# A change to a kernel

A Trainium2 kernel in raw Bass. Each change is traced through the code before it is run; then its result is given, and at the end why.

## The inputs

The reference program's inputs, by name, type and shape:

~~~text
x: float32 [32, 64, 128]
ctx_1024: float32 [32, 64, 128]
mask_BxS2_bf1: bool [32, 64]
L0_xattn_sa_wq: float32 [128, 1024]
L0_xattn_sa_bq: float32 [1024]
L0_xattn_sa_wk: float32 [128, 1024]
L0_xattn_sa_bk: float32 [1024]
L0_xattn_sa_wv: float32 [128, 1024]
L0_xattn_sa_bv: float32 [1024]
L0_xattn_sa_wo: float32 [1024, 128]
L0_xattn_sa_bo: float32 [128]
L0_xattn_ca_wq: float32 [128, 1024]
L0_xattn_ca_bq: float32 [1024]
L0_xattn_ca_wk: float32 [128, 1024]
L0_xattn_ca_bk: float32 [1024]
L0_xattn_ca_wv: float32 [128, 1024]
L0_xattn_ca_bv: float32 [1024]
L0_xattn_ca_wo: float32 [1024, 128]
L0_xattn_ca_bo: float32 [128]
L0_xattn_ffn_w1: float32 [128, 512]
L0_xattn_ffn_b1: float32 [512]
L0_xattn_ffn_w2: float32 [512, 128]
L0_xattn_ffn_b2: float32 [128]
L0_xattn_ln1_g: float32 [128]
L0_xattn_ln1_b: float32 [128]
L0_xattn_ln2_g: float32 [128]
L0_xattn_ln2_b: float32 [128]
L0_xattn_ln3_g: float32 [128]
L0_xattn_ln3_b: float32 [128]
L1_xattn_Wq: float32 [128, 1024]
L1_xattn_Wk: float32 [128, 1024]
L1_xattn_Wv: float32 [128, 1024]
L1_xattn_Wo: float32 [1024, 128]
L1_xattn_ln_gamma: float32 [128]
L1_xattn_ln_beta: float32 [128]
~~~

## The kernel

This version passes the check below. Parts that the changes do not touch are left out, as marked.

~~~python
from contextlib import ExitStack
import numpy as np
import concourse.bass as bass
from concourse import mybir
ALU = mybir.AluOpType
ACT = mybir.ActivationFunctionType
F32 = mybir.dt.float32
F32R = mybir.dt.float32r
BF16 = mybir.dt.bfloat16
AX_X = mybir.AxisListType.X
B, S, E = 32, 64, 128
H, D = 16, 64
PAIRS = H // 2
UNITS = B // 2
CU = 2
CT = CU * 128
LAYERS = 3
N = LAYERS * UNITS
FFN = 512
FC = FFN // 128
HALF = PAIRS // 2
NEG = -1.0e30
BANKS = 4
FIRST, END = -2, N + 2
def projected(u):
    g = u // 2 + 1
    return g if g < N // 2 else None
def ffn_chunk(u):
    g = (u - 5) // 2
    return g if u % 2 and UNITS // 2 <= g < UNITS else None
def attends(u):
    return 0 <= u < N
def turns(u):
    return 0 <= u - 1 < N
def finishes(u):
    return 0 <= u - 2 < N
def rotary(u):
    return projected(u) is not None and projected(u) * 2 // UNITS == 2
def split_heads(u):
    return 2 * UNITS <= u < N
def heads_in_ring(u):
    return finishes(u) and u >= 2 * UNITS
def turned_in(u):
    return projected(u + 1) if u % 2 else projected(u)
def turn_in_step(g):
    return 2 * g - 3 if by_head(2 * g - 2) else 2 * g - 2
def by_head(u):
    return attends(u) and rotary(u)
def fills(u):
    heads = [("O", b, "A") for b in range(2)] if heads_in_ring(u) else []
    turn_in = [("T", 0, "AD")] if u % 2 == 0 and projected(u) is not None and not by_head(u) else []
    values = [("V", j, "A") for j in range(2)] if attends(u) else []
    probabilities = [("P", j, "A") for j in range(2)] if turns(u) else []
    result = [("Y", 0, "D")] if finishes(u) else []
    project = []
    if projected(u) is not None:
        name = "K" if u % 2 else "Q"
        for j in range(4):
            project.append((name + "r", j, "D") if rotary(u) else (name, j, "ADAA"[j]))
    late = u > 0 and u % UNITS == 0
    early, late = ([], values) if late else (values, [])
    next_in = [("T", 0, "AD")] if u % 2 and by_head(u + 1) else []
    if by_head(u):
        ffn = [("FT", 0, "AD")], [("F1", 0, "A"), ("F1", 1, "A")], [("F2", 0, "D")]
        into, inside, outof = ffn if ffn_chunk(u) is not None else ([], [], [])
        return project[:2] + heads + project[2:] + into + values + inside + result + probabilities + outof + next_in
    if ffn_chunk(u) is not None:
        k = len(project) // 2
        return heads + early[:1] + [("FT", 0, "AD")] + early[1:] + probabilities + project[:2] + [("F1", 0, "A")] \
            + project[2:k] + [("F1", 1, "D")] + project[k:] + [("F2", 0, "D")] + result + late + next_in
    if u % 2:
        return heads + early + probabilities + project + result
    k = len(project) // 2
    return heads + turn_in + early + probabilities + project[:k] + result + project[k:] + late
class Tally:
    def __init__(self, events):
        self.events = {u: [tuple(e) for e in events(u)] for u in range(FIRST, END)}
    def before(self, u):
        return sum(len(self.events[v]) for v in range(FIRST, u))
    def at(self, u, *event):
        return self.before(u) + self.events[u].index(event) + 1
FILL = Tally(lambda u: [(n, j) for n, j, _ in fills(u)])
EMPTY_A = Tally(lambda u: [(n, j) for n, j, who in fills(u) if "A" in who])
EMPTY_D = Tally(lambda u: [(n, j) for n, j, who in fills(u) if "D" in who])
ALL_FILLS = [(u, n, j, who) for u in range(FIRST, END) for n, j, who in fills(u)]
SCORED = Tally(lambda u: [()] if attends(u) else [])
SHIFTED = Tally(lambda u: [(0,), (1,)] if attends(u) and not by_head(u) else [])
EXPED = Tally(lambda u: [(0,), (1,)] if attends(u) else [])
NORMED = Tally(lambda u: [(0,), (1,)] if attends(u) else [])
WEIGHTED = Tally(lambda u: [()] if finishes(u) and not heads_in_ring(u) else [])
HEADED = Tally(lambda u: [(0,), (1,)] if finishes(u) and not heads_in_ring(u) else [])
def by_vector(u):
    return u == END - 1
def vector_steps(u):
    softmax = [("sum",), ("recip",)] + ([] if split_heads(u) else [("rinv",)]) if attends(u) else []
    ffn = [("fstat", 0), ("fstat", 1), ("fmv", 0), ("fmv", 1), ("fgain", 0), ("fgain", 1)] if ffn_chunk(u) is not None else []
    ffn_out = [("fout", 0), ("fout", 1)] if ffn_chunk(u - 1) is not None else []
    result = [("stat",), ("mv",)] if finishes(u) else []
    quick = [("gain",), ("out",)] if by_vector(u) else []
    maxima = ([("max", 0)] if split_heads(u) else [("max", 0), ("max", 1)]) if attends(u) else []
    if by_head(u):
        return maxima + ([] if split_heads(u) else [("eighth",)]) + result + ffn + ffn_out + softmax
    return maxima + softmax + ffn + result + ffn_out + quick
VSTEP = Tally(vector_steps)
LN_STEPS = ["eps", "rstd", "mr", "scaled", "norm", "gain"]
def residual_steps(u):
    return [("rbias",), ("rbo",), ("res",)] if finishes(u) and u - 2 < 2 * UNITS else []
PSTEP = Tally(lambda u: residual_steps(u)
              + ([("fres",)] if ffn_chunk(u) is not None else [])
              + ([(n, 0) for n in (LN_STEPS[:2] if by_vector(u) else LN_STEPS + ["out"])] if finishes(u) else [])
              + ([("feps",), ("frstd",)] if ffn_chunk(u) is not None else []))
ROTATED = Tally(lambda u: [(n, j) for n, j, _ in fills(u) if n[1:] == "r"])
def vector_order(u):
    emptied = [("empty", at) for at, (_, _, who) in enumerate(fills(u)) if "D" in who]
    if not attends(u):
        return (emptied[:1] + [("weights", 0), ("weights", 1)] + emptied[1:]) if u < 0 else emptied
    before = [("norm", u - 1, 0), ("norm", u - 1, 1)] if by_head(u - 1) else []
    ffn_out = [("fout", 0)] if ffn_chunk(u - 1) is not None else []
    if by_head(u):
        return [("max", 0)] + ([] if split_heads(u) else [("max", 1)]) + [("weights", 0)] + emptied[:4] + before + emptied[4:] \
            + ffn_out + [("sum", 0)]
    head = [("max", 0)] + ([] if split_heads(u) else [("max", 1)]) + before + [("shift", 0), ("shift", 1), ("weights", 0)]
    n = 1 if u % 2 == 0 and projected(u) is not None or ffn_chunk(u) is not None else 0
    return head + emptied[:n] + [("sum", 0)] + emptied[n:n + 1] + [("norm", u, 0)] + emptied[n + 1:n + 2] \
        + [("norm", u, 1)] + emptied[n + 2:] + ffn_out
def build(nc, a, out):
    ctx = ExitStack()
    with ctx:
        def sb(name, shape, dt=F32):
            return ctx.enter_context(nc.sbuf_tensor(name, shape, dt))
        def psum(name):
            return ctx.enter_context(nc.psum_tensor(name, [128, 512], F32))
        def sem(name):
            return ctx.enter_context(nc.semaphore(name))
        X = sb("X", [128, UNITS, E])
        C = sb("C", [128, UNITS, E])
        xT_hi = sb("xT_hi", [128, 2, CU, 3 * S], F32R)
        xT_lo = sb("xT_lo", [128, 2, CU, 3 * S], F32R)
        cT_hi = sb("cT_hi", [128, UNITS // CU, CU, 3 * S], F32R)
        cT_lo = sb("cT_lo", [128, UNITS // CU, CU, 3 * S], F32R)
        w_raw = [sb(f"w{n}_raw", [128, H * D]) for n in "qkv"]
        w_hi = [sb(f"w{n}_hi", [128, H * D], F32R) for n in "qkv"]
# ... lines 143 to 163 left out
        vv = sb("vv", [128, 2, 2, PAIRS, D])
        probs = sb("probs", [128, 2, H, S])
        probsT = sb("probsT", [128, 2, 512])
        headsT = sb("headsT", [128, PAIRS, 2, S])
# ... lines 168 to 192 left out
        ps_a = ctx.enter_context(nc.psum_tensor("ps_a", [128, 4, 512], F32))
# ... lines 194 to 212 left out
        bvwo_read = sem("bvwo_read")
        filled = sem("filled")
        act_emptied = sem("act_emptied")
        dve_emptied = sem("dve_emptied")
        scored = sem("scored")
        shifted = sem("shifted")
        exped = sem("exped")
        normed = sem("normed")
        weighted = sem("weighted")
        headed = sem("headed")
# ... lines 223 to 229 left out
        def weight(layer, which):
            return a[prefix[layer] + (("w" if layer < 2 else "W") + which)]
        def rows(ap):
            return ap.partition_broadcast(128)
        N_CONST = 2
        EYES, CAUSAL, W1_SPLIT = 4, 7, 9
        READY = 4
        FIRST_MASKED, FIRST_VALID, MASKED, VALID, OTHER_VALID, FOLD = 2, 5, 7, 10, 13, 17
        def parts_ready(layer, n):
            return layer + (2 if n == 0 else 1)
        def new_weights(u, after_input=False):
            if u < 0:
                return {(-2, False): (0, 0), (-2, True): (0, 1), (-1, False): (0, 2)}.get((u, after_input))
            if not after_input and UNITS - 3 <= u <= 2 * UNITS and u % UNITS in (13, 14, 0):
                return (u + 3) // UNITS, {13: 0, 14: 1, 0: 2}[u % UNITS]
            return None
        def inputs_of(g):
            layer, place = g * CU // UNITS, g % (UNITS // CU)
            x = (xT_hi[:, g % 2, :, :], xT_lo[:, g % 2, :, :])
            return x, (cT_hi[:, place, :, :], cT_lo[:, place, :, :]) if layer else x
        def by_unit(columns):
            return columns.rearrange("e (u t) -> e u t", u=CU)
        def turned(j):
            a, b = (turn[:, j % 2, k, :].rearrange("d (h t) -> d h t", h=2) for k in range(2))
            return a, b[:, ::-1, :]
        def ring(u, at):
            return ps_p[(FILL.before(u) + at) % BANKS]
        def head_bank(u, b):
            return ring(u, head_at(u) + b) if heads_in_ring(u) else ps_a[:, 2 + b, :]
        def head_at(u):
            return [n for n, _, _ in fills(u)].index("O")
        @block.sync
        def _(sp):
# ... lines 263 to 282 left out
            sp.dma_start(C[:, :, :], context).then_inc(late_loaded, 16)
            result = out.rearrange("(u b) s e -> (b s) u e", b=2)
            for u in range(1, END + 1):
                if u in (1, UNITS + 1):
# ... lines 287 to 290 left out
                if u == UNITS + 3:
                    sp.wait_ge(filled, FILL.at(UNITS + 1, "Y", 0))
                    sp.dma_start(wo[:, 0, :, :], weight(2, "o").rearrange("(p r) e -> r p e", r=128)).then_inc(wo_loaded, 16)
                done = u - 3
                if 2 * UNITS <= done < N:
# ... lines 296 to 299 left out
                    v = done % 2
                    sp.dma_start(result[:, done % UNITS:done % UNITS + 1, :], y_out[:, v:v + 1, :]).then_inc(stored[v], 16)
            for v in range(2):
                sp.wait_ge(stored[v], 16 * UNITS // 2)
        @block.tensor
        def _(pe):
            mm = nc.tensor.matmul
            def split_product(dst, w, x):
                mm(dst, w[0], x[0], start=True, stop=False)
                mm(dst, w[0], x[1], start=False, stop=False)
                return mm(dst, w[1], x[0], start=False, stop=True)
            def scores(u):
                par, v, layer = u // 2 % 2, u % 2, u // UNITS
                if by_head(u - 1):
                    pe.wait_ge(exped, EXPED.before(u))
                elif SHIFTED.before(u):
                    pe.wait_ge(shifted, SHIFTED.before(u))
                if layer == 2 and v == 0:
                    pe.wait_ge(rotated, ROTATED.before(u))
                elif v == 0:
                    pe.wait_ge(act_emptied, EMPTY_A.at(u - 1, "K", 3))
                    pe.wait_ge(dve_emptied, EMPTY_D.at(u - 1, "K", 1))
                if layer == 2:
                    if u == 2 * UNITS:
                        pe.wait_ge(setup_dve, FOLD)
                        pe.wait_ge(headed, HEADED.before(u))
                    for i in range(4):
                        for b in range(2):
# ... lines 328 to 341 left out
                    return
                for h in range(2):
                    for b in range(2):
                        of = slice(64 * h, 64 * h + 64)
                        m = mask[of, 0 if layer == 0 else 1, u % UNITS, b:b + 1, :]
                        mm(ps_a[64 * b:64 * b + 64, h ^ b, :], eye_bf[of, of], m.broadcast_to([64, 8, S]),
                           start=True, stop=False, skip_group_check=True)
                for p in range(PAIRS):
                    for h in range(2):
                        for b in range(2):
                            t = (2 * v + b) * S
                            of = slice(64 * h, 64 * h + 64)
                            last = mm(ps_a[64 * b:64 * b + 64, h ^ b, 64 * p:64 * p + 64],
                                      qT[of, par, p, t:t + S], kT[of, par, p, t:t + S],
                                      start=False, stop=True, skip_group_check=True)
                last.then_inc(scored, 1)
            def weight_values(u):
                w, last = u - 2, None
                pe.wait_ge(act_emptied, EMPTY_A.at(u - 1, "P", 1))
                if heads_in_ring(u):
                    for b in range(2):
                        bank_free(u, head_at(u) + b)
                for p in range(PAIRS):
                    for g in range(2):
                        for b in range(2):
                            c = g ^ b
                            of = slice(64 * g, 64 * g + 64)
                            q = 128 * (p % HALF) + 64 * b
                            before, last = last, mm(head_bank(u, b)[64 * c:64 * c + 64, 64 * p:64 * p + 64],
                                      vv[of, w % 2, c, p, :], probsT[of, p // HALF, q:q + 64],
                                      start=True, stop=True, skip_group_check=True)
                if heads_in_ring(u):
                    before.then_inc(filled, 1)
                    last.then_inc(filled, 1)
                else:
                    last.then_inc(weighted, 1)
            def bank_free(u, at):
                n = FILL.before(u) + at
                if n >= BANKS:
                    was_u, was_name, was_j, who = ALL_FILLS[n - BANKS]
                    if "A" in who:
                        pe.wait_ge(act_emptied, EMPTY_A.at(was_u, was_name, was_j))
                    if "D" in who:
                        pe.wait_ge(dve_emptied, EMPTY_D.at(was_u, was_name, was_j))
            def fill(u, at, name, j):
                bank = ring(u, at)
                bank_free(u, at)
                if name == "T":
                    g = turned_in(u)
                    layer, first = g * CU // UNITS, g * CU % UNITS
                    if layer == 0:
                        pe.wait_ge([first_x_loaded, second_x_loaded][g] if g < 2 else x_loaded, 16)
                    elif layer == 1:
                        pe.wait_ge(late_loaded, 32)
                        pe.wait_ge(pool_step, PSTEP.at(g * CU + 1 - UNITS + 2, "out", 0))
                    else:
                        pe.wait_ge(dve_step, VSTEP.at(g * CU + 6 - UNITS, "fout", 1))
                    for k in range(CU):
                        last = nc.tensor.transpose(bank[:, 128 * k:128 * k + 128], X[:, first + k, :], eye[:, :])
                    for k in range(CU if layer == 1 else 0):
                        last = nc.tensor.transpose(bank[:, CT + 128 * k:CT + 128 * k + 128], C[:, first + k, :], eye[:, :])
                elif name == "V":
                    if j == 0 and u % UNITS == 0:
                        pe.wait_ge(w_ready[2], parts_ready(u // UNITS, 2))
                    g, layer = u // 2, u // UNITS
                    if layer < 2:
                        pe.wait_ge(repeated, g + 1)
                    x = [s[:, u % 2, S * j:S * j + 2 * S] for s in inputs_of(g)[1]]
                    w = [s[:, :].rearrange("e (p h d) -> e p h d", h=2, d=D)[:, :, j, :] for s in (w_hi[2], w_lo[2])]
                    mm(bank[:, :], x[0], w[0], start=True, stop=False)
                    mm(bank[:, :], x[0], w[1], start=False, stop=False)
                    last = mm(bank[:, :], x[1], w[0], start=False, stop=True)
                elif name == "P":
                    pe.wait_ge(normed, NORMED.at(u - 1, j))
                    for pp in range(HALF):
                        at_head = 2 * (HALF * j + pp)
                        last = nc.tensor.transpose(bank[:, 128 * pp:128 * pp + 128],
                                                   probs[:, (u - 1) % 2, at_head:at_head + 2, :].rearrange("q h k -> q (h k)"),
                                                   eye[:, :])
                elif name[0] in "QK":
                    n_w = "QK".index(name[0])
                    g = projected(u)
                    x = [s[:, :, 0:2 * S] for s in inputs_of(g)[n_w]]
                    if j == 0:
                        pe.wait_ge(act_emptied, EMPTY_A.at(turn_in_step(g), "T", 0))
                        pe.wait_ge(dve_emptied, EMPTY_D.at(turn_in_step(g), "T", 0))
                        if g * CU % UNITS == 0:
                            pe.wait_ge(w_ready[n_w], parts_ready(g * CU // UNITS, n_w) - (1 if name == "Q" and g == 0 else 0))
                    if (name, j, g) == ("Q", 2, 0):
                        pe.wait_ge(w_ready[0], 2)
                    for k in range(2):
                        of = slice(256 * j + k, 256 * j + 256, 2) if name[1:] == "r" else slice(128 * (2 * j + k), 128 * (2 * j + k) + 128)
                        last = split_product(by_unit(bank[:, CT * k:CT * k + CT]),
                                             [s[:, of] for s in (w_hi[n_w], w_lo[n_w])], x)
                elif name == "Y":
                    if heads_in_ring(u):
                        pe.wait_ge(act_emptied, EMPTY_A.at(u, "O", 1))
                    else:
                        pe.wait_ge(headed, HEADED.at(u, 1))
# ... lines 441 to 443 left out
                    for p in range(PAIRS):
                        last = mm(bank[:, 0:E], headsT[:, p, :, :].rearrange("r b q -> r (b q)"), wo[:, layer % 2, p, :],
                                  start=(p == 0), stop=(p == PAIRS - 1))
                elif name == "FT":
                    pe.wait_ge(pool_step, PSTEP.at(u - 2, "out", 0))
                    for v in range(2):
                        k = (u - 5 + v) % 4
                        last = nc.tensor.transpose(bank[:, 128 * v:128 * v + 128], x2[:, k, :], eye[:, :])
                elif name == "F1":
                    if j == 0:
                        pe.wait_ge(setup_pool, W1_SPLIT)
                        pe.wait_ge(act_emptied, EMPTY_A.at(u, "FT", 0))
                        pe.wait_ge(dve_emptied, EMPTY_D.at(u, "FT", 0))
                    for k in range(2):
# ... lines 458 to 461 left out
                else:
                    if by_head(u):
                        pe.wait_ge(act_emptied, EMPTY_A.at(u, "F1", 1))
                    else:
                        pe.wait_ge(act_emptied, EMPTY_A.at(u, "F1", 0))
                        pe.wait_ge(dve_emptied, EMPTY_D.at(u, "F1", 1))
                    for v in range(2):
                        for c in range(FC):
                            last = mm(bank[:, E * v:E * v + E], hT[:, c, 128 * v:128 * v + 128], w2[:, c, :],
                                      start=(c == 0), stop=(c == FC - 1))
                last.then_inc(filled, 1)
            def bias_of_values():
                pe.wait_ge(bv_folded, 2)
                for layer in range(2):
                    last = mm(ps_a[:, 2 + layer, 0:E], ones, turn[:, layer, :, :].rearrange("r h d -> r (h d)")[:, 0:E],
                              start=True, stop=True)
                    last.then_inc(bvwo_done, 1)
            def keep_clock(n):
                for _ in range(n):
                    mm(ps_a[:, 0, 0:128], eye[:, :], eye[:, :], start=True, stop=True)
            pe.wait_ge(setup_pool, EYES)
            keep_clock(2)
            for u in range(FIRST, END):
# ... lines 485 to 488 left out
                if u == 2:
                    pe.wait_ge(bvwo_read, 2)
                if finishes(u) and not heads_in_ring(u):
                    weight_values(u)
                for at, (name, j, _) in enumerate(fills(u)):
                    if (name, j) == ("O", 0):
                        weight_values(u)
                    elif name != "O":
                        fill(u, at, name, j)
                    if u == FIRST and name == "T":
                        keep_clock(4)
                if u == 1:
                    bias_of_values()
        @block.scalar
        def _(act):
            def empty(u, at, name, j):
                bank = ring(u, at)
                act.wait_ge(filled, FILL.before(u) + at + 1)
                if name == "O":
                    ins = nc.scalar.activation(headsT[:, :, j, :], bank[:, :].rearrange("r (p q) -> r p q", q=S), ACT.Copy)
                elif name == "T":
                    g = turned_in(u)
                    for k, (hi, _) in enumerate(inputs_of(g)[:2 if g * CU // UNITS == 1 else 1]):
                        ins = nc.scalar.activation(hi[:, :, 0:2 * S], by_unit(bank[:, CT * k:CT * k + CT]), ACT.Copy)
                elif name == "FT":
                    ins = nc.scalar.activation(x2T_hi[:, :], bank[:, 0:CT], ACT.Copy)
                elif name == "V":
                    ins = nc.scalar.activation(vv[:, u % 2, j, :, :].rearrange("k p d -> k (p d)"), bank[:, :], ACT.Copy)
                elif name == "P":
                    ins = nc.scalar.activation(probsT[:, j, :], bank[:, :], ACT.Copy)
                elif name in ("Q", "K"):
                    g = projected(u)
                    to, bias = (qT, bq) if name == "Q" else (kT, bk)
                    for k in range(2):
                        p = 2 * j + k
                        ins = nc.scalar.activation(to[:, g % 2, p, :], bank[:, CT * k:CT * k + CT], ACT.Identity,
                                                   bias=bias[:, g * CU // UNITS, p:p + 1])
                elif name == "F1":
                    for k in range(2):
                        c = 2 * j + k
                        ins = nc.scalar.activation(hT[:, c, :], bank[:, CT * k:CT * k + CT], ACT.Relu,
                                                   bias=b1[:, c:c + 1])
                ins.then_inc(act_emptied, 1)
            def heads_out(u):
                act.wait_ge(weighted, WEIGHTED.at(u))
                for b in range(2):
                    nc.scalar.activation(headsT[:, :, b, :], head_bank(u, b).rearrange("r (p q) -> r p q", q=S), ACT.Copy)\
                      .then_inc(headed, 1)
            def exponentials(u, j):
                if by_head(u):
                    act.wait_ge(dve_step, VSTEP.at(u, "max", 0) if split_heads(u) else VSTEP.at(u, "eighth"))
                    for n in range(8 * j, 8 * j + 8):
                        if split_heads(u):
                            scale, bank, k = 1.0, n % 4, n // 4
                            at = 4 * bank + k
                        else:
                            scale, bank, k = float(D) ** -0.5, n % 2, n // 2
                            at = PAIRS * bank + k
                        ins = nc.scalar.activation(probs[:, u % 2, n, :], ps_a[:, bank, 64 * k:64 * k + 64], ACT.Exp,
                                                   bias=top[:, at:at + 1], scale=scale)
                    ins.then_inc(exped, 1)
                    return
                act.wait_ge(shifted, SHIFTED.at(u, j))
                if split_heads(u):
                    p = probs[:, u % 2, :, :].rearrange("q (f m) k -> q m f k", m=4)[:, 2 * j:2 * j + 2, :, :]
                    nc.scalar.activation(p, p, ACT.Exp).then_inc(exped, 1)
                    return
                p = probs[:, u % 2, j::2, :]
                nc.scalar.activation(p, p, ACT.Exp, scale=float(D) ** -0.5).then_inc(exped, 1)
            def split_high(u, after_input=False):
                if new_weights(u, after_input) is None:
                    return
                layer, n = new_weights(u, after_input)
                if (layer, n) == (0, 0):
                    act.wait_ge(half_loaded, 16)
                    nc.scalar.activation(w_hi[0][:, 0:H * D // 2], w_raw[0][:, 0:H * D // 2], ACT.Copy).then_inc(w_hi_ready[0], 1)
                    act.wait_ge(w_loaded[0], 16)
                    nc.scalar.activation(w_hi[0][:, H * D // 2:H * D], w_raw[0][:, H * D // 2:H * D], ACT.Copy)\
                      .then_inc(w_hi_ready[0], 1)
                    return
                act.wait_ge(w_loaded[n], 16 * (layer + 1))
                if layer:
                    act.wait_ge(filled, FILL.before(u))
                ins = nc.scalar.activation(w_hi[n][:, :], w_raw[n][:, :], ACT.Copy)
                ins.then_inc(w_hi_ready[n], 1)
            for u in range(FIRST, END):
                if u != FIRST:
                    split_high(u)
                if u == 2:
                    act.wait_ge(const_loaded, 16 * N_CONST)
                if finishes(u) and not heads_in_ring(u):
                    heads_out(u)
                waiting = list(range(2)) if attends(u) else []
                if by_head(u):
                    for at, (name, j, who) in enumerate(fills(u)):
                        if "A" not in who:
                            continue
                        while waiting and ((name, j) == ("V", 0) or (name, j) == ("O", 0) and len(waiting) == 2):
                            exponentials(u, waiting.pop(0))
                        empty(u, at, name, j)
                    continue
                for at, (name, j, who) in enumerate(fills(u)):
                    if "A" not in who:
                        continue
                    if waiting and name not in ("O", "T"):
                        exponentials(u, waiting.pop(0))
                    empty(u, at, name, j)
                    if name == "T":
                        if u == FIRST:
                            split_high(u)
                        split_high(u, after_input=True)
                        if u == -2:
                            act.wait_ge(first_loaded, 16)
                for j in waiting:
                    exponentials(u, j)
        @block.vector
        def _(dve):
            V = nc.vector
            def empty(u, at):
                name, j, _ = fills(u)[at]
                bank = ring(u, at)
                if name[1:] == "r":
                    if j >= 2:
                        dve.wait_ge(rotated, ROTATED.at(u, name, j - 2))
                    elif ROTATED.before(u):
                        dve.wait_ge(rotated, ROTATED.before(u))
                if name in ("T", "FT"):
                    dve.wait_ge(act_emptied, EMPTY_A.at(u, name, j))
                else:
                    dve.wait_ge(filled, FILL.before(u) + at + 1)
                if name == "T":
                    g = turned_in(u)
                    for k, (hi, lo) in enumerate(inputs_of(g)[:2 if g * CU // UNITS == 1 else 1]):
                        ins = V.tensor_tensor(lo[:, :, 0:2 * S], by_unit(bank[:, CT * k:CT * k + CT]),
                                              hi[:, :, 0:2 * S].bitcast(F32), ALU.subtract)
                elif name == "FT":
                    ins = V.tensor_tensor(x2T_lo[:, :], bank[:, 0:CT], x2T_hi[:, :].bitcast(F32), ALU.subtract)
                elif name in ("Q", "K"):
                    g = projected(u)
                    to, bias = (qT, bq) if name == "Q" else (kT, bk)
                    for k in range(2):
                        p = 2 * j + k
                        ins = V.tensor_scalar(to[:, g % 2, p, :], bank[:, CT * k:CT * k + CT],
                                              bias[:, g * CU // UNITS, p:p + 1], None, ALU.add)
                elif name[1:] == "r":
                    ins = V.tensor_tensor(turn[:, j % 2, :, :].rearrange("d a (h b t) -> d a h b t", h=2, t=S),
                                          bank[:, None, :].broadcast_to([128, 2, 512])
                                          .rearrange("d a (h b t) -> d a h b t", h=2, t=S),
                                          rope[:, "QK".index(name[0]), :, None, :].broadcast_to([128, 4, 4, S])
                                          .rearrange("d (a h) b t -> d a h b t", a=2), ALU.mult)
                elif name == "F1":
                    for k in range(2):
                        c = 2 + k
                        ins = V.tensor_scalar(hT[:, c, :], bank[:, CT * k:CT * k + CT], b1[:, c:c + 1], 0.0,
                                              ALU.add, ALU.max)
                elif name == "F2":
                    dve.wait_ge(pool_step, PSTEP.at(u, "fres"))
                    ins = V.tensor_tensor(fz[:, :, :], bank[:, 0:2 * E].rearrange("t (v e) -> t v e", v=2),
                                          fres[:, :, :], ALU.add)
                elif name == "Y":
                    add, unit = res[:, None, :], (u - 2) % UNITS
                    if residual_steps(u):
                        dve.wait_ge(pool_step, PSTEP.at(u, "res"))
                    else:
                        dve.wait_ge(pool_step, PSTEP.at(u - 2, "out", 0))
                        add = X[:, unit:unit + 1, :]
                    ins = V.tensor_tensor(z[:, u % 2:u % 2 + 1, :], bank[:, None, 0:E], add, ALU.add)
                ins.then_inc(dve_emptied, 1)
# ... lines 657 to 667 left out
                if name == "Y":
# ... lines 669 to 672 left out
                    if by_vector(u):
# ... lines 674 to 680 left out
                        V.scalar_tensor_tensor(y_out[:, v, :], z[:, v, :], small[:, 1:2], shift_[:, 3, :],
                                               ALU.mult, ALU.add).then_inc(dve_step, 1)
            def ffn_out(u):
                dve.wait_ge(pool_step, PSTEP.at(u - 1, "frstd"))
                for v in range(2):
                    dve.wait_ge(dve_step, VSTEP.at(u - 1, "fgain", v))
                    V.scalar_tensor_tensor(X[:, (u - 6 + v) % UNITS, :], fz[:, v, :], frstd[:, v:v + 1], shift_[:, 2, :],
                                           ALU.mult, ALU.add).then_inc(dve_step, 1)
            def score_heads(u, j):
                if split_heads(u):
                    return ps_a[:, 2 * j:2 * j + 2, 0:256].rearrange("q m (f k) -> q m f k", k=S)
                return ps_a[:, j, :].rearrange("q (p k) -> q p k", k=S)
            def maximum(u, j):
                dve.wait_ge(scored, SCORED.at(u))
                if split_heads(u):
                    V.tensor_reduce(top[:, :].rearrange("q (m f) -> q m f", m=4),
                                    ps_a[:, :, 0:256].rearrange("q m (f k) -> q m f k", k=S), AX_X, ALU.max,
                                    negate=by_head(u)).then_inc(dve_step, 1)
                else:
                    V.tensor_reduce(top[:, PAIRS * j:PAIRS * j + PAIRS], score_heads(u, j), AX_X, ALU.max)\
                     .then_inc(dve_step, 1)
                    if by_head(u) and j == 1:
                        dve.wait_ge(dve_step, VSTEP.at(u, "max", 1))
                        V.tensor_scalar(top[:, :], top[:, :], -float(D) ** -0.5, None, ALU.mult).then_inc(dve_step, 1)
            def shift(u, j):
                dve.wait_ge(dve_step, VSTEP.at(u, "max", 0 if split_heads(u) else j))
                if split_heads(u):
                    V.tensor_tensor(probs[:, u % 2, :, :].rearrange("q (f m) k -> q m f k", m=4)[:, 2 * j:2 * j + 2, :, :],
                                    score_heads(u, j),
                                    top[:, :].rearrange("q (m f) -> q m f", m=4)[:, 2 * j:2 * j + 2, :, None]
                                    .broadcast_to([128, 2, 4, S]), ALU.subtract).then_inc(shifted, 1)
                else:
                    V.tensor_tensor(probs[:, u % 2, j::2, :], score_heads(u, j),
                                    top[:, PAIRS * j:PAIRS * j + PAIRS, None].broadcast_to([128, PAIRS, S]), ALU.subtract)\
                     .then_inc(shifted, 1)
            def sums(u):
                if u == 0:
                    keys_at_all(0, slice(0, READY), FIRST_MASKED, FIRST_VALID)
                dve.wait_ge(exped, EXPED.at(u, 1))
                V.tensor_reduce(total[:, :], probs[:, u % 2, :, :], AX_X, ALU.add).then_inc(dve_step, 1)
                dve.wait_ge(dve_step, VSTEP.at(u, "sum"))
                V.reciprocal(inv[:, :], total[:, :]).then_inc(dve_step, 1)
                if split_heads(u):
                    return
                dve.wait_ge(dve_step, VSTEP.at(u, "recip"))
                unit = u % UNITS
                V.tensor_scalar(rinv[:, :], inv[:, :], valid[:, u // UNITS, unit:unit + 1], None, ALU.mult)\
                 .then_inc(dve_step, 1)
            def normalise(u, j):
                if j == 0:
                    dve.wait_ge(dve_step, VSTEP.at(u, "recip" if split_heads(u) else "rinv"))
                p = probs[:, u % 2, 8 * j:8 * j + 8, :]
                factor = inv if split_heads(u) else rinv
                V.tensor_tensor(p, p, factor[:, 8 * j:8 * j + 8, None].broadcast_to([128, 8, S]), ALU.mult)\
                 .then_inc(normed, 1)
            def split_rest(u, after_input):
                if new_weights(u, after_input) is None:
                    return
                layer, n = new_weights(u, after_input)
# ... lines 740 to 749 left out
            def masks(units, count):
                V.tensor_scalar(mask[:, 1, units, :, :], mask_u8[:, units, :, :], -NEG, NEG, ALU.mult, ALU.add)\
                 .then_inc(setup_dve, 1)
                dve.wait_ge(setup_dve, count - 1)
                n = units.stop - units.start
                V.tensor_tensor(mask[:, 0, units, :, :].rearrange("q u b k -> q (u b) k"),
                                mask[:, 1, units, :, :].rearrange("q u b k -> q (u b) k"),
                                causal[:, None, :].broadcast_to([128, 2 * n, S]), ALU.min).then_inc(setup_dve, 1)
            def keys_at_all(kind, units, masked, count):
                dve.wait_ge(setup_dve, masked)
                for b in range(2):
                    of = slice(64 * b, 64 * b + 64)
                    V.tensor_reduce(valid[of, kind, units], mask[of, kind, units, b, :], AX_X, ALU.max).then_inc(setup_dve, 1)
                dve.wait_ge(setup_dve, count - 1)
                V.tensor_scalar(valid[:, kind, units], valid[:, kind, units], NEG / 2, None, ALU.is_gt).then_inc(setup_dve, 1)
                dve.wait_ge(setup_dve, count)
            def before_m1():
                dve.wait_ge(mask_loaded, 16)
                dve.wait_ge(setup_pool, CAUSAL)
                masks(slice(0, READY), FIRST_MASKED)
            def before_2():
                dve.wait_ge(const_loaded, 16 * N_CONST)
                masks(slice(READY, UNITS), MASKED)
                for layer in range(2):
                    dve.wait_ge(bvwo_done, layer + 1)
                    V.tensor_copy(bvwo[:, layer, :], ps_a[:, 2 + layer, 0:E]).then_inc(bvwo_read, 1)
            V.memset(valid[:, 2, :], 1.0)
            for u in range(FIRST, END):
# ... lines 778 to 790 left out
                for name, *which, j in vector_order(u):
                    if name == "max":
                        maximum(u, j)
                    elif name == "shift":
                        shift(u, j)
                    elif name == "sum":
                        sums(u)
                    elif name == "norm":
                        normalise(which[0], j)
                    elif name == "fout":
                        ffn_out(u)
                    elif name == "weights":
                        split_rest(u, j == 1)
                        if u == -2 and j == 1:
                            dve.wait_ge(first_loaded, 16)
                    else:
                        empty(u, j)
        @block.gpsimd
        def _(pool):
            G = nc.gpsimd
            def chain(u, *event):
                pool.wait_ge(pool_step, PSTEP.at(u, *event))
            def settled(u, *event):
                if PSTEP.at(u, *event) > 1:
                    pool.wait_ge(pool_step, PSTEP.at(u, *event) - 1)
            def repeat(u):
                pool.wait_ge(act_emptied, EMPTY_A.at(u, "T", 0))
                pool.wait_ge(dve_emptied, EMPTY_D.at(u, "T", 0))
                for part in inputs_of(projected(u))[1]:
                    last = G.tensor_copy(part[:, :, 2 * S:3 * S], part[:, :, 0:S].bitcast(F32))
                last.then_inc(repeated, 1)
            def rotate(u, groups):
                for j in groups:
                    name, to = ("Kr", kT) if u % 2 else ("Qr", qT)
                    pool.wait_ge(dve_emptied, EMPTY_D.at(u, name, j))
                    G.tensor_tensor(to[:, projected(u) % 2, 2 * j:2 * j + 2, :], *turned(j), ALU.add).then_inc(rotated, 1)
            def residual(u):
                layer, unit = (u - 2) // UNITS, (u - 2) % UNITS
                if u > 2:
                    pool.wait_ge(dve_emptied, EMPTY_D.at(u - 1, "Y", 0))
                settled(u, "rbias")
                G.tensor_tensor(zn[:, :], bvwo[:, layer, :], valid[:, layer, unit:unit + 1].broadcast_to([128, E]), ALU.mult)\
                 .then_inc(pool_step, 1)
                chain(u, "rbias")
                G.tensor_tensor(zn[:, :], zn[:, :], bo[:, layer, :], ALU.add).then_inc(pool_step, 1)
                chain(u, "rbo")
                G.tensor_tensor(res[:, :], zn[:, :], X[:, unit, :], ALU.add).then_inc(pool_step, 1)
            def layer_norm(u, src, stats, dst, n, eps):
                tt = G.tensor_tensor
# ... lines 840 to 882 left out
            def before_1():
                pool.wait_ge(first_loaded, 16)
                pool.wait_ge(wo_loaded, 32)
                for layer in range(2):
                    stage = turn[:, layer, :, :].rearrange("r h d -> r (h d)")
                    G.tensor_tensor(stage.rearrange("r (p d) -> r p d", p=PAIRS), wo[:, layer, :, :],
                                    bv[:, layer, :, None].broadcast_to([128, PAIRS, E]), ALU.mult).then_inc(bv_step, 1)
                    for k in range(3):
                        pool.wait_ge(bv_step, 3 * layer + k + 1)
                        half = 512 >> k
                        G.tensor_tensor(stage[:, 0:half], stage[:, 0:half], stage[:, half:2 * half], ALU.add)\
                         .then_inc(bv_step if k < 2 else bv_folded, 1)
            def before_2():
                pool.wait_ge(w1_loaded, 16)
                G.tensor_copy(w1_hi[:, :], w1_raw).then_inc(setup_pool, 1)
                pool.wait_ge(setup_pool, W1_SPLIT - 1)
                G.tensor_tensor(w1_lo[:, :], w1_raw, w1_hi[:, :].bitcast(F32), ALU.subtract).then_inc(setup_pool, 1)
                pool.wait_ge(const_loaded, 16 * N_CONST)
                pool.wait_ge(x_loaded, 16)
                pool.wait_ge(second_x_loaded, 16)
                pool.wait_ge(first_x_loaded, 16)
                pool.wait_ge(bvwo_read, 2)
# ... lines 905 to 927 left out
_INS = ['x', 'ctx_1024', 'mask_BxS2_bf1',
# ... lines 929 to 934 left out
def rotary_tables():
    inv_freq = (1.0 / 10000.0 ** (np.arange(0, D, 2, dtype=np.float32) / np.float32(D))).astype(np.float32)
    angle = np.arange(S, dtype=np.float32)[None, :] * np.tile(inv_freq, 4)[:, None]
    cos, sin = np.cos(angle).astype(np.float32), np.sin(angle).astype(np.float32)
    keys = np.stack([cos, cos, sin, -sin], axis=1)
    return np.ascontiguousarray(np.stack([keys * np.float32(D ** -0.5), keys], axis=1))
def kernel(**inputs):
# ... lines 942 to 954 left out
    aps = {name: nc.dram_tensor("in_" + name, v.shape, mybir.dt.from_np(v.dtype), kind="ExternalInput").ap()
           for name, v in arrays.items()}
    out = nc.dram_tensor("out_0", (B, S, E), F32, kind="ExternalOutput").ap()
# ... lines 958 to 961 left out
~~~

## The check

Each version is built for the chip and then run in the instruction-level simulator with its race detector on. The run must end, and the outputs must be finite and agree with the reference within bounds. A version can fail by a data race, a semaphore race, a deadlock, NaN or inf, wrong values, a read of memory that it has not written, or a refusal by the build. The simulator fills memory that was never written with NaN and refuses most reads of bytes that still belong to an earlier tile. The race detector takes semaphore waits and drains, with what follows from them, as order. Queue order serves between TensorE's matmuls and transposes, except in the row-tile case below; on another engine it does not order a compute instruction's write after an earlier compute instruction's read, whatever the distance. It also counts as data races, when nothing orders them, two engines on one PSUM bank and 32-partition quadrant, reads included; two matmuls from different row tiles of one tiling mode into one bank and quadrant; and two Pool instructions in which different Q7 cores both read or both write the same 16 partitions, the cores being counted from each operand's start partition. A wait on an engine's compute instruction covers its earlier compute instructions. Most reads of SBUF or PSUM bytes last written under another tensor's name are refused, padding included.

## Change 1, to the kernel above

~~~diff
--- before.py
+++ after.py
@@ -46,11 +46,14 @@
     return 2 * g - 3 if by_head(2 * g - 2) else 2 * g - 2
 def by_head(u):
     return attends(u) and rotary(u)
+def defers(u):
+    return by_head(u) and u > 2 * UNITS - 1
 def fills(u):
     heads = [("O", b, "A") for b in range(2)] if heads_in_ring(u) else []
     turn_in = [("T", 0, "AD")] if u % 2 == 0 and projected(u) is not None and not by_head(u) else []
     values = [("V", j, "A") for j in range(2)] if attends(u) else []
-    probabilities = [("P", j, "A") for j in range(2)] if turns(u) else []
+    probabilities = [("P", j, "A") for j in range(2)] if turns(u) and not defers(u) else []
+    deferred = [("PP", j, "A") for j in range(2)] if defers(u - 1) else []
     result = [("Y", 0, "D")] if finishes(u) else []
     project = []
     if projected(u) is not None:
@@ -63,7 +66,7 @@
     if by_head(u):
         ffn = [("FT", 0, "AD")], [("F1", 0, "A"), ("F1", 1, "A")], [("F2", 0, "D")]
         into, inside, outof = ffn if ffn_chunk(u) is not None else ([], [], [])
-        return project[:2] + heads + project[2:] + into + values + inside + result + probabilities + outof + next_in
+        return deferred + into + project[:2] + heads + project[2:] + values + inside + result + probabilities + outof + next_in
     if ffn_chunk(u) is not None:
         k = len(project) // 2
         return heads + early[:1] + [("FT", 0, "AD")] + early[1:] + probabilities + project[:2] + [("F1", 0, "A")] \
@@ -71,7 +74,7 @@
     if u % 2:
         return heads + early + probabilities + project + result
     k = len(project) // 2
-    return heads + turn_in + early + probabilities + project[:k] + result + project[k:] + late
+    return deferred + heads + turn_in + early + probabilities + project[:k] + result + project[k:] + late
 class Tally:
     def __init__(self, events):
         self.events = {u: [tuple(e) for e in events(u)] for u in range(FIRST, END)}
@@ -117,11 +120,14 @@
     before = [("norm", u - 1, 0), ("norm", u - 1, 1)] if by_head(u - 1) else []
     ffn_out = [("fout", 0)] if ffn_chunk(u - 1) is not None else []
     if by_head(u):
-        return [("max", 0)] + ([] if split_heads(u) else [("max", 1)]) + [("weights", 0)] + emptied[:4] + before + emptied[4:] \
-            + ffn_out + [("sum", 0)]
-    head = [("max", 0)] + ([] if split_heads(u) else [("max", 1)]) + before + [("shift", 0), ("shift", 1), ("weights", 0)]
+        n = 4 if ffn_chunk(u) is None else 5
+        turn_in = [e for e in emptied if fills(u)[e[1]][0] == "T"]
+        early, late = ([("weights", 0)], []) if u == 2 * UNITS else ([], [("weights", 0)])
+        return [("max", 0)] + ([] if split_heads(u) else [("max", 1)]) + emptied[:n - 2] + early + emptied[n - 2:n] + before \
+            + [e for e in emptied[n:] if e not in turn_in] + ffn_out + [("sum", 0)] + late + turn_in
+    head = [("max", 0)] + ([] if split_heads(u) else [("max", 1)]) + before + [("shift", 0), ("shift", 1)]
     n = 1 if u % 2 == 0 and projected(u) is not None or ffn_chunk(u) is not None else 0
-    return head + emptied[:n] + [("sum", 0)] + emptied[n:n + 1] + [("norm", u, 0)] + emptied[n + 1:n + 2] \
+    return head + emptied[:n] + [("sum", 0)] + emptied[n:n + 1] + [("weights", 0), ("norm", u, 0)] + emptied[n + 1:n + 2] \
         + [("norm", u, 1)] + emptied[n + 2:] + ffn_out
 def build(nc, a, out):
     ctx = ExitStack()
@@ -357,7 +363,10 @@
                 last.then_inc(scored, 1)
             def weight_values(u):
                 w, last = u - 2, None
-                pe.wait_ge(act_emptied, EMPTY_A.at(u - 1, "P", 1))
+                if defers(u - 1):
+                    pe.wait_ge(act_emptied, EMPTY_A.at(u, "PP", 1))
+                else:
+                    pe.wait_ge(act_emptied, EMPTY_A.at(u - 1, "P", 1))
                 if heads_in_ring(u):
                     for b in range(2):
                         bank_free(u, head_at(u) + b)
@@ -411,12 +420,13 @@
                     mm(bank[:, :], x[0], w[0], start=True, stop=False)
                     mm(bank[:, :], x[0], w[1], start=False, stop=False)
                     last = mm(bank[:, :], x[1], w[0], start=False, stop=True)
-                elif name == "P":
-                    pe.wait_ge(normed, NORMED.at(u - 1, j))
+                elif name in ("P", "PP"):
+                    unit = u - len(name)
+                    pe.wait_ge(normed, NORMED.at(unit, j))
                     for pp in range(HALF):
                         at_head = 2 * (HALF * j + pp)
                         last = nc.tensor.transpose(bank[:, 128 * pp:128 * pp + 128],
-                                                   probs[:, (u - 1) % 2, at_head:at_head + 2, :].rearrange("q h k -> q (h k)"),
+                                                   probs[:, unit % 2, at_head:at_head + 2, :].rearrange("q h k -> q (h k)"),
                                                    eye[:, :])
                 elif name[0] in "QK":
                     n_w = "QK".index(name[0])
@@ -514,7 +524,7 @@
                     ins = nc.scalar.activation(x2T_hi[:, :], bank[:, 0:CT], ACT.Copy)
                 elif name == "V":
                     ins = nc.scalar.activation(vv[:, u % 2, j, :, :].rearrange("k p d -> k (p d)"), bank[:, :], ACT.Copy)
-                elif name == "P":
+                elif name in ("P", "PP"):
                     ins = nc.scalar.activation(probsT[:, j, :], bank[:, :], ACT.Copy)
                 elif name in ("Q", "K"):
                     g = projected(u)
@@ -535,6 +545,8 @@
                     nc.scalar.activation(headsT[:, :, b, :], head_bank(u, b).rearrange("r (p q) -> r p q", q=S), ACT.Copy)\
                       .then_inc(headed, 1)
             def exponentials(u, j):
+                if j == 0 and defers(u - 1):
+                    act.wait_ge(filled, FILL.at(u, "PP", 1))
                 if by_head(u):
                     act.wait_ge(dve_step, VSTEP.at(u, "max", 0) if split_heads(u) else VSTEP.at(u, "eighth"))
                     for n in range(8 * j, 8 * j + 8):
@@ -590,7 +602,7 @@
                 for at, (name, j, who) in enumerate(fills(u)):
                     if "A" not in who:
                         continue
-                    if waiting and name not in ("O", "T"):
+                    if waiting and name not in ("O", "T", "PP"):
                         exponentials(u, waiting.pop(0))
                     empty(u, at, name, j)
                     if name == "T":
@@ -703,6 +715,8 @@
                         dve.wait_ge(dve_step, VSTEP.at(u, "max", 1))
                         V.tensor_scalar(top[:, :], top[:, :], -float(D) ** -0.5, None, ALU.mult).then_inc(dve_step, 1)
             def shift(u, j):
+                if j == 0 and defers(u - 1):
+                    dve.wait_ge(filled, FILL.at(u, "PP", 1))
                 dve.wait_ge(dve_step, VSTEP.at(u, "max", 0 if split_heads(u) else j))
                 if split_heads(u):
                     V.tensor_tensor(probs[:, u % 2, :, :].rearrange("q (f m) k -> q m f k", m=4)[:, 2 * j:2 * j + 2, :, :],
~~~

### Trace

1. Hunks in order.
- `defers(u)`: new predicate.
- `fills`: "P" dropped where `defers(u)`; "PP" added where `defers(u - 1)`, placed first in by-head steps and in the plain even step; "FT" moves to the front of by-head steps. This renumbers ring banks, `filled`, `act_emptied` and, where "FT" moves, `dve_emptied`.
- `vector_order`: by-head steps empty FT plus four rotary banks, then norms; "weights" goes late (except u = 32), "T" last. Plain steps: "weights" goes after the sum.
- `weight_values`: other wait. `fill`: PP reads `probs[:, unit % 2]`. ACT `empty`: PP writes `probsT`.
- `exponentials`, `shift`: a new wait on `filled` at PP 1. ACT's plain loop holds exponentials back for PP.

2. Ranges. UNITS = 16, N = 48. `projected(u)` is u // 2 + 1 below 24, so u ≤ 45; rotary needs g = 16..23, so `by_head` is u = 30..45. `u > 31` gives `defers` = 32..45, PP at 33..46. FFN chunks run on odd 21..35, hence by-head at 31, 33, 35. Is each unit transposed exactly once? P at 31 takes unit 30; 32 has neither; PP at 33 takes `u - len(name)` = 31; PP at 46 takes 44 and P at 46 takes 45; P at 47, 48 take 46, 47. None is missed or doubled.

3. Is PP dropped by any branch of `fills`? 33..45 return through the by-head branch, 46 is even without FFN and reaches the last return. Both start with `deferred`.

4. Does `weight_values` wait on events that exist? u = 32: `defers(31)` false, `EMPTY_A.at(31, "P", 1)` exists. u = 33..46: PP 1 of the same step. u = 47: P at 46. In the fills, PP precedes O, so PE has issued the PP transposes before blocking, and ACT reaches PP before O. No cycle there.

5. `probsT` has one generation. Could ACT overwrite it while PE still reads? PP of u is filled after `weight_values(u - 1)` on PE, and ACT waits that fill; a wait on an instruction covers its earlier ones. At 46 the order is PP0 PP1 O0 O1 V0 V1 P0 P1 Y: P of unit 45 comes after the O products of unit 44, so ACT's `filled` wait on P orders the overwrite. Closed.

6. `probs` has two slots; unit u - 2 now lives until step u, the very slot unit u writes. For u = 33, `exponentials(33, 0)` writes `probs[:, 1]` while PP reads unit 31 there. ACT first runs `act.wait_ge(filled, FILL.at(u, "PP", 1))`; exp 1 is later on ACT behind the same wait. That also orders the write after norm(31), since PP waits `NORMED.at(unit, j)`. At 46 the first writer is `shift`, which has the matching DVE wait. At 47, shift writes slot 1, read by P of 46; `maximum` waits `scored` of 47. The scores call itself is in a left-out line, but `SCORED` is met by PE after step 46 if it is issued in its step, as its place in the tallies implies. At 32, slot 0 held unit 30, and ACT emptied P of 31 before. Closed.

7. Are the normed values ready? Norm(u - 1) sits in DVE's step u, so unit u - 2 was normalised in u - 1; PP at the front of u does not depend on step u's DVE work. At 46, norm(45) precedes shift and P of 46 needs only it. `inv` is rewritten by the reciprocal after norm(u - 1) read it: `dve.wait_ge(dve_step, VSTEP.at(u, "sum"))` is a wait on a later DVE instruction, covering the norm. The Trainium skill's page on VectorE says its drain does not make same-engine reuse safe, so this wait is needed, and it stands.

8. Do tallies still match issue order? DVE by-head at 33: D fills FT, Kr0..3, Y, F2, T; n = 5 gives FT Kr0 Kr1, Kr2 Kr3, norms, Y F2, sum, T. T is last in `fills` too, so `dve_emptied` counts hold. At 32: Qr0 Qr1, weights, Qr2 Qr3, norms, Y, sum. At 30 n = 4, no norm. `VSTEP` by-head: maxima, result, ffn, ffn_out, softmax; same order, as T and weights have no entry there. ACT follows `fills` everywhere.

9. Ring cycle at 33: PP0 PP1 FT K0 K1 O0 O1 K2 K3 V0 V1 F1 F1 Y F2 T. O0 takes PP1's bank, O1 FT's (A and D): FT on DVE waits ACT's copy, which stands before exp 0. K2 needs K0 emptied, V0 needs O0, F1 needs K2 and K3, Y needs V0, F2 needs V1, T needs the first F1. ACT: PP, FT, exp 0 (needs DVE max), O, exp 1, V, F1, T. DVE's T after the sum needs exp 1, which stands before V0. Step 34: PP0, PP1, Q0, Q1 take the banks of F1, Y, F2, T; all get emptied without step 34. No cycle.

10. At 31: FT K0..3 V V F1 F1 Y P P F2 T. P waits norm(30), placed after Kr3; no later fill is needed for Kr3. FT first waits `PSTEP.at(29, "out", 0)`; Pool's main loop is left out, yet that is step 29's work, and passing FFN steps also place FT before projections. Hanging would need Pool to put that output behind step 31's rotation, which nothing printed suggests.

11. Can late weights starve a projection? New weights come at 13, 14, 16, 29, 30, 32.
- 16: V fills are late and wait `w_ready[2]`. DVE: T, sum, Q1, weights. The sum needs exp 1, popped at ACT's P1; Q1 comes before V0 in PE's order. V0's bank is Q1's, V1's is Y's; Y comes after weights and one norm, neither needing V. Met.
- 32: V again, weights after Qr1, ahead of V0. Met.
- 30: K weights after sum(30), used at 31; 13, 14, 29 feed the following step.
`split_rest` is partly left out; ACT's half waits `FILL.before(u)`.

12. Step 46 for hangs: Y takes V0's bank, and ACT empties V0 after exp 0, which needs shift, which needs only PP 1 filled. DVE reaches Y after sum(46); exp 1 is popped at V1. No wait points backwards.

13. Operands: PP uses the existing transpose into a whole fp32 bank and an ACT copy to SBUF; the shapes are P's. `bank_free` reads `who` "A" for PP, matching its only reader. `vv`: V of u overwrites unit u - 2's values, and its fills stay after O in PE's order.

14. Forecast: no fault follows from the printed lines. The riskiest access is the exponentials of step u over the slot PP is reading; `act.wait_ge(filled, FILL.at(u, "PP", 1))` and its twin in `shift` close it. What remains is a left-out line naming a "P" event of 32..45, or Pool's order. A pass is expected.

Verdict before the run: it passes the check (chance of passing: 84 in 100).

### Result

The version passed the check. It also gave the right result on a Trainium2 chip.

## Why change 1 passed

A near version deadlocked:

~~~text
DeadlockException: Deadlock detected!
simulate(): machine quiescent with 22 timeline(s) still parked — deadlock:
  core 0 I-10020: parked on SemWait { wait: SyncWait { sync_type: semaphore, id: 125, ant_name: Some("filled"), wait_mode: sem_ge_imm, wait_value: Some(343), wait_reg: None }, receive_overhead_ns: 11 }
  core 0 I-11322: parked on SemWait { wait: SyncWait { sync_type: semaphore, id: 134, ant_name: Some("dve_step"), wait_mode: sem_ge_imm, wait_value: Some(271), wait_reg: None }, receive_overhead_ns: 8 }
[cut]
~~~

From that version to this one:

~~~diff
--- before.py
+++ after.py
@@ -123,6 +123,7 @@
         n = 4 if ffn_chunk(u) is None else 5
         turn_in = [e for e in emptied if fills(u)[e[1]][0] == "T"]
-        return [("max", 0)] + ([] if split_heads(u) else [("max", 1)]) + emptied[:n] + before \
-            + [e for e in emptied[n:] if e not in turn_in] + ffn_out + [("sum", 0), ("weights", 0)] + turn_in
+        early, late = ([("weights", 0)], []) if u == 2 * UNITS else ([], [("weights", 0)])
+        return [("max", 0)] + ([] if split_heads(u) else [("max", 1)]) + emptied[:n - 2] + early + emptied[n - 2:n] + before \
+            + [e for e in emptied[n:] if e not in turn_in] + ffn_out + [("sum", 0)] + late + turn_in
     head = [("max", 0)] + ([] if split_heads(u) else [("max", 1)]) + before + [("shift", 0), ("shift", 1)]
     n = 1 if u % 2 == 0 and projected(u) is not None or ffn_chunk(u) is not None else 0
@@ -715,4 +716,6 @@
                         V.tensor_scalar(top[:, :], top[:, :], -float(D) ** -0.5, None, ALU.mult).then_inc(dve_step, 1)
             def shift(u, j):
+                if j == 0 and defers(u - 1):
+                    dve.wait_ge(filled, FILL.at(u, "PP", 1))
                 dve.wait_ge(dve_step, VSTEP.at(u, "max", 0 if split_heads(u) else j))
                 if split_heads(u):
~~~

The easiest break was `("weights", 0)` at step 32. There `new_weights(32)` is `(2, 2)`: the last layer's value weights, which DVE finishes in `split_rest`. PE fills Qr0 Qr1 O0 O1 Qr2 Qr3 V0 V1 Y in that order, and V0 first waits on `w_ready[2]`.

The near version put weights after the sum, so behind DVE's emptying of Y. Recounting `fills` gives 334 fills before step 32, so Y is fill 343, exactly the parked `filled` wait. DVE waits for Y, PE cannot reach Y before V0, and V0 waits for weights queued behind Y on DVE. The other wait, `dve_step` 271, recounts to `("mv",)` of step 32, a later result of the same Y; the message names no engine for it.

This version breaks the cycle with `early, late = ([("weights", 0)], []) if u == 2 * UNITS`. Weights now stand between Qr1 and Qr2, and neither earlier fill needs V0. The kernel before the change had weights directly after the maximum.

The deciding rule comes from the code's queue orders, confirmed by the message: an in-order engine must not queue a producer behind a wait that needs its product. `split_rest` is partly left out, but the counts fit.

The trace in hindsight. The forecast was right. Step 11 decided it: "32: V again, weights after Qr1, ahead of V0" is the order the near version lacked, though step 14 ranked the `probs` slot as riskier.

Step 7 is false in "does not make same-engine reuse safe": the skill page says this of read-after-write, while rewriting `inv` is a write after a read; the check's rule covers that.

Step 8 is false in "norms, Y, sum": `ffn_chunk(31)` is 13, so `("fout", 0)` stands between Y and sum.

Step 12's "needs only PP 1 filled" leaves out that `shift` also waits on `dve_step` for the maximum, which waits for `scored`; that wait needs no later fill of step 46, so the step's conclusion stands.

Step 6's scores order, step 10's Pool order and step 11's `split_rest` rested partly on left-out lines; the pass settles the doubts for the simulated run. For step 6, DVE's wait for Y of 46, filled after P, also orders shift 47.

To carry over. When a weight-preparation step moves later in one engine's queue, list for each step that loads weights which fill uses them first in that same step, and check that no earlier entry of the queue waits for a fill issued after that use.
